# A change to a kernel

A Trainium2 kernel in Tile for eight cores. Each change is traced through the code before it is run; then its result is given, and at the end why.

## The reference

~~~python
import numpy as np
import jax
import jax.numpy as jnp
def _softmax(x, axis=-1):
    return jax.nn.softmax(x, axis=axis)
def _gelu(x):
    return jax.nn.gelu(x, approximate=True)
def _silu(x):
    return jax.nn.silu(x)
def _sigmoid(x):
    return jax.nn.sigmoid(x)
def _layernorm(x, axis=-1, eps=1e-05):
    m = jnp.mean(x, axis=axis, keepdims=True)
    v = jnp.var(x, axis=axis, keepdims=True)
    return (x - m) / jnp.sqrt(v + eps)
def _scatter_add(tgt, idx, src, axis=0):
    return tgt.at[idx].add(src)
def _segment_sum(src, seg, n):
    return jax.ops.segment_sum(src, seg, n)
kernel_name = 'mk_rec_standalone_d1_rec_r8_2b2dd8'
def setup_float32(seed: int=0):
    np.random.seed(seed)
    _w = jnp.asarray
    def _rec_inputs():
        import jax
        import jax.numpy as jnp
        _rk = jax.random.key(0)
        r_features = jax.random.uniform(jax.random.fold_in(_rk, 1), (1024, 2, 5128), jnp.float32, 0.0, 1)
        r_stm = 0.00782532 + 1.00527 * jax.random.normal(jax.random.fold_in(_rk, 2), (1024, 2, 1), jnp.float32)
        return (r_features, r_stm)
    r_features, r_stm = _rec_inputs()
    def _L0_rec_setup():
        import jax, jax.numpy as jnp
        import numpy as np
        B, P, NUM_FEATURES, M = (512, 2, 5128, 512)
        key = jax.random.key(0)
        ks = jax.random.split(key, 8)
        return {'features': jax.random.uniform(ks[0], (B, P, NUM_FEATURES), dtype=jnp.float32), 'stm': jax.random.normal(ks[1], (B, P, 1), dtype=jnp.float32), 'W_ft': jax.random.normal(ks[2], (M, NUM_FEATURES), dtype=jnp.float32) * 0.01, 'b_ft': jax.random.normal(ks[3], (M,), dtype=jnp.float32) * 0.01, 'W1': jax.random.normal(ks[4], (32, 2 * M), dtype=jnp.float32) * 0.05, 'b1': jax.random.normal(ks[5], (32,), dtype=jnp.float32) * 0.05, 'W2': jax.random.normal(ks[6], (1, 32), dtype=jnp.float32) * 0.1, 'b2': jax.random.normal(ks[7], (1,), dtype=jnp.float32) * 0.1}
    _L0_rec_all = _L0_rec_setup()
    _L0_rec_in = {k: v for k, v in _L0_rec_all.items() if k in ('W_ft', 'b_ft', 'W1', 'b1', 'W2', 'b2')}
    del _L0_rec_all
    return {'r_features': r_features, 'r_stm': r_stm, 'L0_rec_W_ft': _L0_rec_in['W_ft'], 'L0_rec_b_ft': _L0_rec_in['b_ft'], 'L0_rec_W1': _L0_rec_in['W1'], 'L0_rec_b1': _L0_rec_in['b1'], 'L0_rec_W2': _L0_rec_in['W2'], 'L0_rec_b2': _L0_rec_in['b2']}
def reference_float32(r_features, r_stm, L0_rec_W_ft, L0_rec_b_ft, L0_rec_W1, L0_rec_b1, L0_rec_W2, L0_rec_b2):
    import jax
    import jax.numpy as jnp
    def _L0_rec_ref(features, stm, W_ft, b_ft, W1, b1, W2, b2):
        import jax, jax.numpy as jnp
        import numpy as np
        B, P, NUM_FEATURES, M = (512, 2, 5128, 512)
        w = jnp.einsum('bpf,mf->bpm', features, W_ft) + b_ft
        accumulator = stm * w
        l1_x = jnp.clip(accumulator, 0.0, 1.0).reshape(features.shape[0], -1)
        l2_x = jnp.clip(l1_x @ W1.T + b1, 0.0, 1.0)
        return l2_x @ W2.T + b2
    y = _L0_rec_ref(r_features, r_stm, L0_rec_W_ft, L0_rec_b_ft, L0_rec_W1, L0_rec_b1, L0_rec_W2, L0_rec_b2)
    return y
_drawn_inputs = setup_float32
def setup_float32(seed=0):
    import zlib
    import numpy as np
    out = dict(_drawn_inputs(seed))
    spreads = {}
    factors = {'L0_rec_b_ft': 2.797}
    for name, (base, spread) in spreads.items():
        noise = np.random.default_rng([zlib.crc32(name.encode()), seed]).standard_normal(out[name].shape)
        drawn = base * np.exp(spread * noise) if base else spread * noise
        out[name] = jnp.asarray(drawn.astype(out[name].dtype))
    for name, factor in factors.items():
        out[name] = (out[name] * factor).astype(out[name].dtype)
    return out
def setup_inputs():
    return {k: jnp.asarray(v).astype(jnp.bfloat16) for k, v in setup_float32(0).items()}
def reference(**inputs):
    out = reference_float32(**{k: v.astype(jnp.float32) for k, v in inputs.items()})
    return jax.tree.map(lambda v: v.astype(jnp.bfloat16), out)
~~~

## The kernel

This version passes the check below.

~~~python
import contextlib
from concourse import bass, mybir
from concourse.replica_groups import get_hbm_peer
ALU = mybir.AluOpType
AF = mybir.ActivationFunctionType
BF = mybir.dt.bfloat16
F32 = mybir.dt.float32
ET = mybir.EngineType
HALF = 256
K = 2564
KS = 256
KREM = 4
BLK = 64
KN = KS + KREM
KQ = (K - KN) // 4
CHUNKS = (4, 5)
WPARTS = ((0, 1), (1, 1), (2, 1), (3, 1)), ((0, 2), (2, 2))
def input_shard_spec():
    pair = ("core_a", "core_b")
    return {"r_features": (pair, None, "hbm"), "r_stm": (pair, None, None), "L0_rec_W_ft": (None, "hbm")}
def kernel(tc, ins, outs):
    nc = tc.nc
    F = ins["r_features"][:, :, :].rearrange("b p k -> (b p) k")
    W = ins["L0_rec_W_ft"]
    Wg = W[:, :].rearrange("(g r) k -> r g k", r=32)
    W1 = ins["L0_rec_W1"]
    with tc.sbuf_pool(name="sb", bufs=1) as sb, tc.psum_pool(name="ps", bufs=1) as ps:
        accs = [ps.tile([128, 2, HALF], F32, name=f"accs{h}") for h in range(2)]
        acck = [ps.tile([128, HALF], F32, name=f"acck{m}") for m in range(4)]
        tps = [ps.tile([128, HALF], F32, name=f"tps{i}") for i in range(2)]
        cols = [slice(0, 192), slice(192, 256)]
        last_k = [acck[3][:, 0:192], tps[1][:, 0:64]]
        warm = sb.tile([128, 512], BF, name="warm")
        ident = sb.tile([128, 128], BF, name="ident")
        wn = sb.tile([128, 4, KN], BF, name="wn")
        fn = sb.tile([128, 4, KN], BF, name="fn")
        wnr = sb.tile([128, 2, 2, 2, 32], BF, name="wnr")
        fnr = sb.tile([128, 2, 128], BF, name="fnr")
        wnT = [[sb.tile([128, 256], BF, name=f"wnT{h}_{k}") for k in range(2)] for h in range(2)]
        fnT = [sb.tile([128, 2, 256], BF, name=f"fnT{k}") for k in range(2)]
        XF, XW, TF, TW = [], [], [], []
        for c, nb in enumerate(CHUNKS):
            spans = [(b, min(2, nb - b)) for b in range(0, nb, 2)]
            XF.append([sb.tile([128, 8, nb * BLK], BF, name=f"xf{c}_{h}") for h in range(2)])
            XW.append({(m, t): sb.tile([128, 4 * t, nb * BLK], BF, name=f"xw{c}_{m}") for m, t in WPARTS[c]})
            TF.append([[(b, n, sb.tile([128, n, 256, 2], BF, name=f"tf{c}_{h}_{b}"))
                        for b, n in (((0, 1), (1, 1), (2, 2)) if (c, h) == (0, 1) else spans)] for h in range(2)])
            TW.append([[(b, n, sb.tile([128, n, 128, 2], BF, name=f"tw{c}_{m}_{b}")) for b, n in (spans if c == 0 and m < 3 or m == 0 else [(0, nb)])] for m in range(4)])
        bias = sb.tile([128, 4], BF, name="bias")
        biasf = sb.tile([128, 4], F32, name="biasf")
        trf = sb.tile([128, 256], BF, name="trf")
        trw = sb.tile([128, 256], BF, name="trw")
        TS = [sb.tile([128, n, 256, 2], BF, name=f"ts{b}") for b, n, _ in TF[1][1]]
        x1 = sb.tile([128, 8, 32], BF, name="x1")
        t1 = sb.tile([128, 8, 32], BF, name="t1")
        stmb = sb.tile([128, HALF], BF, name="stmb")
        b1r = sb.tile([1, 32], BF, name="b1r")
        ones = sb.tile([1, 128], BF, name="ones")
        scr = sb.tile([1, 128], BF, name="scr")
        w2b = sb.tile([128, 33], BF, name="w2b")
        send = sb.tile([128, 4, HALF], BF, name="send")
        recvs = [sb.tile([128, HALF], BF, name=f"recvs{i}") for i in range(2)]
        recv = sb.tile([128, 4, HALF], BF, name="recv")
        z = [sb.tile([128, HALF], F32, name=f"z{m}") for m in range(4)]
        u = [send[:, 0, :]] + [sb.tile([128, HALF], BF, name=f"u{m}")[:] for m in range(1, 4)]
        l1x = [sb.tile([128, HALF], BF, name=f"l1x{m}") for m in range(4)]
        l2 = sb.tile([128, 33], BF, name="l2")
        prod = sb.tile([128, 33], BF, name="prod")
        col = sb.tile([128, 32], BF, name="col")
        mine = sb.tile([128, 32], BF, name="mine")
        every = sb.tile([4, 8, 32], BF, name="every")
        l1ps = tps[0][:, 0:32]
        order = {ET.PE, ET.DVE, ET.SP, ET.Activation}
        with (
            contextlib.ExitStack() as stack,
            nc.allow_non_contiguous_dma(reason="small parameter loads"),
        ):
            stack.enter_context(tc.manual_schedule(engines=order))
            nc.vector.memset(warm[:], 0.0)
            nc.gpsimd.memset(ident[:], 1.0)
            nc.gpsimd.affine_select(out=ident[:], in_=ident[:], compare_op=ALU.is_equal, fill=0.0, base=0,
                                    pattern=[[-1, 128]], channel_multiplier=1)
            nc.vector.memset(fnr[:], 0.0)
            nc.vector.memset(wnr[:], 0.0)
            def load_w(eng, c, part, c0, n, qs=range(4)):
                m, t = part
                for q in qs:
                    s = KN + KQ * q + c0
                    eng.dma_start(out=XW[c][part][32 * q:32 * q + 32, :, :], in_=Wg[:, 4 * m:4 * (m + t), s:s + n])
            def load_f(c, h, c0, n):
                src = F[bass.ds(offs[h], HALF), :].rearrange("(g r) k -> r g k", r=32)
                for q in range(4):
                    s = KN + KQ * q + c0
                    nc.sync.dma_start(out=XF[c][h][32 * q:32 * q + 32, :, :], in_=src[:, :, s:s + n])
            def natural(x):
                return x[:, 0:KN].rearrange("(t p) k -> p t k", p=128)
            for t in range(2):
                nc.scalar.dma_start(out=fn[:, 2 * t:2 * t + 2, 0:KN], in_=natural(F[256 * t:256 * t + 256, :]))
            for eng, t in ((nc.gpsimd, 0), (nc.scalar, 2)):
                eng.dma_start(out=wn[:, t:t + 2, 0:KN], in_=natural(W[128 * t:128 * t + 256, :]))
            vpar = nc.vector.snap(nc.vector.partition_id() % 2)
            slots = [nc.vector.snap(256 - vpar * 256), nc.vector.snap(vpar * 256)]
            gslots = [nc.vector.snap(64 - vpar * 64), nc.vector.snap(vpar * 64)]
            n = CHUNKS[0] * BLK
            par = nc.sync.snap(nc.sync.partition_id() % 2)
            offs = [nc.sync.snap(HALF - par * HALF), nc.sync.snap(par * HALF)]
            load_w(nc.scalar, 0, (0, 1), 0, n, (2, 3))
            nc.scalar.copy(scr[:], ident[0:1, :])
            for part in WPARTS[0]:
                load_w(nc.gpsimd, 0, part, 0, n, (0, 1))
                if part[0] == 0:
                    for t, x in ((ones, 1.0), (l2, 1.0), (col, 0.0)):
                        nc.gpsimd.memset(t[:], x)
            nc.gpsimd.dma_start(out=bias[:], in_=ins["L0_rec_b_ft"][:].rearrange("(m p) -> p m", p=128))
            load_f(0, 0, 0, n)
            for part in WPARTS[0][1:]:
                load_w(nc.sync, 0, part, 0, n, (2, 3))
            load_f(0, 1, 0, n)
            c0, n = n, CHUNKS[1] * BLK
            load_f(1, 0, c0, n)
            stm = ins["r_stm"][:, :, :].rearrange("b p o -> o (b p)")
            for part in WPARTS[1]:
                load_w(nc.sync, 1, part, c0, n)
                if part[0] == 0:
                    nc.sync.dma_start(out=stmb[:], in_=stm[:, bass.ds(offs[1], HALF)].to_broadcast([128, HALF]))
            load_f(1, 1, c0, n)
            nc.sync.dma_start(out=b1r[:], in_=ins["L0_rec_b1"][:].unsqueeze(0))
            nc.sync.dma_start(out=w2b[:, 0:32], in_=ins["L0_rec_W2"][:, :].to_broadcast([128, 32]))
            nc.sync.dma_start(out=w2b[:, 32:33], in_=ins["L0_rec_b2"][:].unsqueeze(1).to_broadcast([128, 1]))
            started = [set(), set()]
            def mm_s(m, lhsT, rhs):
                h = m // 2
                nc.tensor.matmul(accs[h][:, m % 2, :], lhsT=lhsT, rhs=rhs, start=not started[0] & {h}, stop=False, skip_group_check=True)
                started[0].add(h)
            def mm_k(m, lhsT, rhs, last=False):
                if m == 3:
                    for acc, c in zip(last_k, cols):
                        nc.tensor.matmul(acc, lhsT=lhsT, rhs=rhs[:, c], start=m not in started[1], stop=last, skip_group_check=True)
                    started[1].add(m)
                    return
                nc.tensor.matmul(acck[m][:], lhsT=lhsT, rhs=rhs, start=m not in started[1], stop=last, skip_group_check=True)
                started[1].add(m)
            def flip_pe(banks, src, h, dsts):
                for kt in range(2):
                    off = 256 * kt if len(banks) == 1 else 0
                    out = banks[kt % len(banks)].bitcast(BF)[:, off:off + 256]
                    for t in range(2):
                        nc.tensor.transpose(out[:, 128 * t:128 * t + 128], src[:, 2 * h + t, 128 * kt:128 * kt + 128], ident[:])
                    if len(banks) == 2:
                        nc.vector.tensor_copy(dsts[kt], out)
                if len(banks) == 1:
                    for kt in range(2):
                        nc.vector.tensor_copy(dsts[kt], banks[0].bitcast(BF)[:, 256 * kt:256 * kt + 256])
            def flip_w(banks, h):
                flip_pe(banks, wn, h, [t[:] for t in wnT[h]])
            def flip_f(banks, h):
                flip_pe(banks, fn, h, [t[:].rearrange("p s r -> p (s r)")[:, bass.ds(slots[h], 256)] for t in fnT])
            def flip_rem(bank, src, t):
                nc.tensor.transpose(bank.bitcast(BF)[:, 128 * t:128 * t + 128],
                                    src[:, t], ident[:])
            def spread_f(h):
                nc.vector.tensor_copy(fnr[:, :, bass.ds(gslots[h], 64)].rearrange("p i (g k) -> p i g k", g=2)[:, :, :, 0:KREM],
                                      fn[:, 2 * h:2 * h + 2, KS:KN].unsqueeze(2).to_broadcast([128, 2, 2, KREM]))
            def idle(n):
                for i in range(n):
                    nc.tensor.matmul(acck[3][:], lhsT=warm[:, 0:128], rhs=warm[:, 0:256], start=True, stop=True)
            def flip(dst, src, b, n):
                s = src[:, :, b * BLK:(b + n) * BLK].bitcast(F32).rearrange("p g (b r) -> p b g r", b=n)
                d = dst[:].rearrange("p b n two -> p b (n two)").bitcast(F32).rearrange("p b (g r) -> p b g r", r=32)
                nc.vector.transpose(d, s)
            def mm_nat(mm, h, m):
                for kt in range(2):
                    mm(m, wnT[m // 2][kt][:, 128 * (m % 2):128 * (m % 2) + 128], fnT[kt][:, h, :])
            def flips_w(c, m, spans=slice(None)):
                (first, t), = [p for p in WPARTS[c] if p[0] <= m < p[0] + p[1]]
                flips(TW[c][m][spans], XW[c][first, t][:, 4 * (m - first):4 * (m - first) + 4, :])
            def flips(dst, src):
                for b, n, t in dst:
                    flip(t, src, b, n)
            for h in range(2):
                nc.vector.memset(fnT[0][0:1].rearrange("p s r -> p (s r)")[:, bass.ds(slots[h], 2)], 0.0)
            idle(9)
            for h in range(2):
                spread_f(h)
            flip_f([t[:] for t in acck[0:2]], 0)
            flip_f([t[:] for t in acck[2:4]], 1)
            for i in range(2):
                nc.scalar.copy(wnr[:, i, :, :, 0:KREM], wn[:, i:4:2, KS:KN].unsqueeze(1).to_broadcast([128, 2, 2, KREM]))
            flip_w([t[:] for t in tps], 0)
            flip_w([accs[1][:].rearrange("p a b -> p (a b)")], 1)
            for m in range(2):
                mm_nat(mm_k, 1, m)
            for i in range(2):
                flip_rem(tps[0][:, 0:128], wnr[:].rearrange("p i f g k -> p i (f g k)"), i)
            for i in range(2):
                flip_rem(tps[0][:, 128:256], fnr, i)
            nc.scalar.copy(trw[:], tps[0][:].bitcast(BF)[:, 0:256])
            nc.scalar.copy(trf[:], tps[0][:].bitcast(BF)[:, 256:512])
            for m in range(2, 4):
                mm_nat(mm_k, 1, m)
            for m in range(4):
                mm_nat(mm_s, 0, m)
            def block(tiles, b):
                return next(t[:, b - b0] for b0, n, t in tiles if b0 <= b < b0 + n)
            def bulk(mm, c, h, ms, end=False, scaled=False, blocks=None):
                for m in ms:
                    for b in blocks or range(CHUNKS[c]):
                        tf = TS[b // 2][:, b % 2] if scaled else block(TF[c][h], b)
                        tw = block(TW[c][m], b)
                        for e in range(2):
                            kw = {"last": True} if end and (b + 1, e) == (CHUNKS[c], 1) else {}
                            mm(m, tw[:, :, e], tf[:, :, e], **kw)
            def rem(mm, m, q):
                lo, hi = 32 * q, 32 * q + KREM
                mm(m, trw[lo:hi, 128 * (m % 2):128 * (m % 2) + 128], trf[lo:hi, :])
            flips_w(0, 0)
            flips(TF[0][0], XF[0][0])
            for m in range(1, 4):
                flips_w(0, m)
            flips(TF[0][1], XF[0][1])
            for i in range(2):
                rem(mm_s, i, 0)
                rem(mm_s, 2 + i, 1)
                rem(mm_k, i, 2)
                rem(mm_k, 2 + i, 3)
            bulk(mm_s, 0, 0, range(4))
            for b in range(CHUNKS[0]):
                bulk(mm_k, 0, 1, range(4), blocks=(b,))
            flips(TF[1][0], XF[1][0])
            nc.vector.memset(every[:, 0, 0:2], 0.0)
            cc = stack.enter_context(tc.collective(replica_groups=[list(range(8))], shared_outs=[recv[:], every[:]], sems=2))
            got, done = cc.sems
            nc.gpsimd.tensor_copy(x1[:, 0, 0:2], TF[1][0][0][2][:, 0, 0, :])
            for q in range(4):
                nc.gpsimd.dma_start(out=x1[32 * q:32 * q + 32, :, :], in_=W1[:, :].rearrange("j (t f) -> j t f", t=8)[:, :, 32 * q:32 * q + 32])
            for m in range(2):
                flips_w(1, m)
            nc.scalar.copy(biasf[:], bias[:])
            nc.vector.scalar_tensor_tensor(acck[2][:], acck[2][:], biasf[:, 2:3], stmb[:], op0=ALU.add, op1=ALU.mult)
            flips_w(1, 2)
            for acc, c in zip(last_k, cols):
                nc.vector.scalar_tensor_tensor(acc, acc, biasf[:, 3:4], stmb[:, c], op0=ALU.add, op1=ALU.mult)
            flips_w(1, 3)
            nc.vector.transpose(t1[:].rearrange("p t j -> p (t j)"), x1[:].rearrange("p t j -> p (t j)"))
            flips(TF[1][1], XF[1][1])
            for (b, n, tf), ts in zip(TF[1][1], TS):
                eng = nc.vector if n == 2 else nc.gpsimd
                eng.tensor_tensor(ts[:], tf[:], stmb[:].unsqueeze(1).unsqueeze(3).to_broadcast([128, n, 256, 2]), op=ALU.mult)
            for h in range(2):
                bulk(mm_s, 1, 0, (2 * h, 2 * h + 1))
                nc.scalar.copy(send[:, 2 * h:2 * h + 2, :], accs[h][:, :, :])
            for arm in tc.SwitchCoreId([ET.Pool], n=128):
                peer = get_hbm_peer(arm.pa)
                cc.remote_dma(recv[:], send[:], remote_sem=got, pid=peer.peer_pid, routing_id=peer.peer_routing_id,
                              dma_engine_mask=peer.peer_dma_mask)
            def l1mm(m, last=False):
                for p in range(2):
                    nc.tensor.matmul(l1ps, lhsT=l1x[m][:].rearrange("f (b p) -> f p b", p=2)[:, p, :], rhs=t1[:, 4 * p + m, :],
                                     start=False, stop=last and p == 1)
            def clip(out, x):
                nc.vector.tensor_scalar(out, x, 0.0, 1.0, op0=ALU.max, op1=ALU.min)
            for m in (1, 0, 2):
                bulk(mm_k, 1, 1, (m,), end=True, scaled=m > 1)
                if m == 1:
                    cc.wait_inc(got, 16, acquire=[recv[:]], expected_ns=5000)
                    for i in (1, 0):
                        nc.gpsimd.tensor_tensor(recvs[i][:], recv[:, 2 + i, :], stmb[:], op=ALU.mult)
                    for acc, c in zip(last_k, cols):
                        nc.vector.tensor_tensor(acc, acc, recvs[1][:, c], op=ALU.add)
                if m < 2:
                    nc.vector.scalar_tensor_tensor(z[m][:], acck[m][:], biasf[:, m:m + 1], recv[:, m, :], op0=ALU.add, op1=ALU.add)
            nc.gpsimd.tensor_tensor(u[0], z[0][:], stmb[:], op=ALU.mult)
            nc.vector.tensor_tensor(u[1], z[1][:], stmb[:], op=ALU.mult)
            nc.vector.tensor_tensor(u[2], acck[2][:], recvs[0][:], op=ALU.add)
            clip(l1x[1][:], u[1])
            clip(l1x[2][:], u[2])
            clip(l1x[0][:], u[0])
            for i, (acc, c) in enumerate(zip(last_k, cols)):
                for b in range(CHUNKS[1]):
                    tw = block(TW[1][3], b)
                    for e in range(2):
                        nc.tensor.matmul(acc, lhsT=tw[:, :, e], rhs=TS[b // 2][:, b % 2, c, e], start=False,
                                         stop=(b + 1, e) == (CHUNKS[1], 1), skip_group_check=True)
                clip(l1x[3][:, c], acc)
            nc.tensor.matmul(l1ps, lhsT=ones[:], rhs=b1r[:], start=True, stop=False)
            for m in (1, 2, 0, 3):
                l1mm(m, last=m == 3)
            nc.vector.tensor_scalar(l2[:, 0:32], l1ps, 0.0, 1.0, op0=ALU.max, op1=ALU.min)
            nc.vector.scalar_tensor_tensor(prod[:], l2[:], 1.0, w2b[:], op0=ALU.mult, op1=ALU.mult, accum_out=col[:, 0:1])
            nc.vector.transpose(mine[:], col[:])
            rows = mine[:].rearrange("(q r) f -> q r f", r=32)[:, 0]
            cc.remote_dma_broadcast_einops(every[:], rows, remote_sem=done, repeat="R p f -> S p R f")
            cc.wait_inc(done, 16, acquire=[every[:]])
        nc.sync.dma_start(out=outs[0][:, :].flatten().rearrange("(r q f) -> q r f", r=8, q=4), in_=every[:])
~~~

## The check

Each version is built for the chip and then run in the instruction-level simulator with its race detector on. The run must end, and the outputs must be finite and agree with the reference within bounds. A version can fail by a data race, a semaphore race, a deadlock, NaN or inf, wrong values, a read of memory that it has not written, or a refusal by the build. The simulator fills memory that was never written with NaN and refuses most reads of bytes that still belong to an earlier tile. Tile gives a tile its slot at its first write; tiles of one tag take their slots in the order in which the code first writes them, while other ready work may be reordered; a deadlock over slots is found when the kernel is built.

## Change 1, to the kernel above

~~~diff
--- before.py
+++ after.py
@@ -106,17 +106,12 @@
             offs = [nc.sync.snap(HALF - par * HALF), nc.sync.snap(par * HALF)]
             load_w(nc.scalar, 0, (0, 1), 0, n, (2, 3))
             nc.scalar.copy(scr[:], ident[0:1, :])
-            for part in WPARTS[0]:
-                load_w(nc.gpsimd, 0, part, 0, n, (0, 1))
-                if part[0] == 0:
-                    for t, x in ((ones, 1.0), (l2, 1.0), (col, 0.0)):
-                        nc.gpsimd.memset(t[:], x)
-            nc.gpsimd.dma_start(out=bias[:], in_=ins["L0_rec_b_ft"][:].rearrange("(m p) -> p m", p=128))
+            load_w(nc.gpsimd, 0, WPARTS[0][0], 0, n, (0, 1))
             load_f(0, 0, 0, n)
             for part in WPARTS[0][1:]:
                 load_w(nc.sync, 0, part, 0, n, (2, 3))
             load_f(0, 1, 0, n)
-            c0, n = n, CHUNKS[1] * BLK
+            c0, n_a, n = n, n, CHUNKS[1] * BLK
             load_f(1, 0, c0, n)
             stm = ins["r_stm"][:, :, :].rearrange("b p o -> o (b p)")
             for part in WPARTS[1]:
@@ -183,6 +178,12 @@
             for h in range(2):
                 spread_f(h)
             flip_f([t[:] for t in acck[0:2]], 0)
+            nc.gpsimd.tensor_copy(XW[0][1, 1][0:64, 0, 0:2], fnr[0:64, 0, 0:2])
+            for t, x in ((ones, 1.0), (l2, 1.0), (col, 0.0)):
+                nc.gpsimd.memset(t[:], x)
+            for part in WPARTS[0][1:]:
+                load_w(nc.gpsimd, 0, part, 0, n_a, (0, 1))
+            nc.gpsimd.dma_start(out=bias[:], in_=ins["L0_rec_b_ft"][:].rearrange("(m p) -> p m", p=128))
             flip_f([t[:] for t in acck[2:4]], 1)
             for i in range(2):
                 nc.scalar.copy(wnr[:, i, :, :, 0:KREM], wn[:, i:4:2, KS:KN].unsqueeze(1).to_broadcast([128, 2, 2, KREM]))
~~~

### Trace

1. Hunks in order.
 - Hunk 1a: the Pool loop over `WPARTS[0]` with quarters (0, 1), the three memsets of `ones`, `l2`, `col`, and the `bias` DMA leave their early place. Only `load_w(nc.gpsimd, 0, WPARTS[0][0], 0, n, (0, 1))` stays there. Buffers: `XW[0][0, 1]`, partitions 0-63.
 - Hunk 1b: `c0, n = n, ...` becomes `c0, n_a, n = n, n, CHUNKS[1] * BLK`.
 - Hunk 2: after `flip_f([t[:] for t in acck[0:2]], 0)` come a new Pool `tensor_copy` from `fnr[0:64, 0, 0:2]` to `XW[0][1, 1][0:64, 0, 0:2]`, then the memsets, the loads of parts 1 to 3 for quarters 0 and 1, and the `bias` DMA.
 - No PSUM bank, explicit semaphore, tag or tile shape changes.

2. Names and values. At hunk 1b the old `n` is `CHUNKS[0] * BLK` = 4 * 64 = 256. The right side is evaluated first, so `c0` = 256, `n_a` = 256, `n` = 5 * 64 = 320. The following `load_f(1, 0, c0, n)` and `load_w(nc.sync, 1, part, c0, n)` get 256 and 320 as before. Is `n_a` rebound before hunk 2? The functions between have their own parameters, and `idle(n)` and `flip(..., n)` bind locals. Nothing assigns `n_a`, so the late loads use 256 columns, which is the last dim of `XW[0]` tiles (`nb * BLK` = 256).

3. Does the new loop variable leak harm a closure? The hunk rebinds `t`, `x` and `part` in `kernel`. `flips_w` binds its own `t` by unpacking, `flip_pe` has its own loop `t`, `natural(x)` and `clip(out, x)` have parameters, and the comprehensions have their own scope. The later `for t in ...` forms rebind before use. No reader sees a stale `t`.

4. Coverage of chunk 0 of W. Part (0, 1): quarters 2, 3 on scalar, 0, 1 on Pool early. Parts (1, 1), (2, 1), (3, 1): quarters 2, 3 by `load_w(nc.sync, 0, part, 0, n, (2, 3))` while `n` is still 256, and quarters 0, 1 by the late Pool loop over `WPARTS[0][1:]`. Trip one, q = 0: s = 260 + 576 * 0 + 0 = 260, rows `Wg[:, 4:8, 260:516]` to `XW[0][1, 1][0:32]`. Middle trip, part (2, 1), q = 1: s = 836, `Wg[:, 8:12, 836:1092]` to partitions 32-63. Last trip, part (3, 1), q = 1: s = 836, `Wg[:, 12:16, 836:1092]`. All 128 partitions of the four tiles are filled, with the same source ranges as before.

5. The new copy's operands. `XW[0][1, 1]` means the dict key (1, 1), which `WPARTS[0]` contains. That tile is [128, 4, 256], so `[0:64, 0, 0:2]` is [64, 2]. `fnr` is [128, 2, 128], so `fnr[0:64, 0, 0:2]` is also [64, 2]. Both are bf16 in SBUF, start at partition 0 and at element 0 of the row, and step one row in dim 0. GpSimd may run `tensor_copy`, and the Trainium skill's GPSIMD Engine Reference bars it only from PSUM, which is not involved. Legal.

6. Are the read bytes written? `nc.vector.memset(fnr[:], 0.0)` covers the whole tile first. `spread_f(0)` and `spread_f(1)` then write the windows at `gslots[h]`, one of which begins at 0 and the other at 64, depending on the core's parity. The copy follows both in the code, so each read byte is either a memset zero or a value of `fn`, whose columns KS to KN-1 were loaded by the scalar DMAs. Finite, and defined on both parities. The dynamic offset makes the exact window unknown at build, but Tile records the accesses to the tile and orders the read behind its writers.

7. Does the copy leave wrong bytes in `XW[0][1, 1]`? It writes partitions 0-63, columns 0-1 of group 0. The DMAs that follow write partitions 0-31 and 32-63 over all groups and 256 columns, so both overlap the copy and come after it in the traced order. Could a DMA land before the copy? Pool is not in `order = {ET.PE, ET.DVE, ET.SP, ET.Activation}`, so ready Pool work may be reordered; yet each of these two DMAs has a write-after-write dependence on the copy, which Tile turns into an order. The GPSIMD page's warning about Q7 cores is about a following instruction that does not wait on the producer's completion; here the dependence supplies that wait. The DMA data is the final content, and `flips_w(0, 1)` reads after it.

8. Does the copy collide with the sync loads of the same tile? Those write `[32 * q : 32 * q + 32]` for q = 2, 3, that is partitions 64-127; the copy touches 0-63. Disjoint bytes. If the tracking were coarser, the copy would only wait for SP DMAs traced earlier, which wait on nothing from Pool. No race and no cycle there.

9. Parts (2, 1) and (3, 1) have no gating copy. Their DMAs are first writes of partitions 0-63, so running earlier or later than the copy is harmless. `flips_w(0, 2)` and `flips_w(0, 3)` are traced afterwards and wait for them.

10. Deadlock. The copy waits for DVE's `spread_f`, which wait for the scalar-queue `fn` DMAs and the DVE memsets. Does any of that wait on moved Pool work? DVE's work before it is memsets and slot registers. The PE's `flip_f` needs `ident`, made by the first two Pool instructions, still in front. The ACT copy `nc.scalar.copy(scr[:], ident[0:1, :])` needs `ident` only. The first DVE instruction needing a moved load is `flips_w(0, 1)`, well after `spread_f`. So edges go DVE `spread_f` to Pool copy to DMA to DVE flip, forward in each ordered queue. Even a strictly ordered Pool queue closes no cycle.

11. Memsets and `bias`. `ones` is first read by `nc.tensor.matmul(l1ps, lhsT=ones[:], ...)` near the end. `l2` column 32 is first read by `prod`; columns 0-31 are rewritten by the DVE clip after the memset in trace order. `col` has column 0 written by `accum_out` and the rest read by `nc.vector.transpose(mine[:], col[:])`. `bias` is first read by `nc.scalar.copy(biasf[:], bias[:])`, after the collective opens. All four writers still precede those reads in the code, so Tile's dependences carry over.

12. Slots and space. Every tile has its own name with `bufs=1`, and no tile or shape is added. The first write of `XW[0][1, 1]` moves from a Pool DMA to an SP DMA, with no earlier holder to release. No slot wait arises.

13. Semaphores. The number of Pool DMAs is unchanged (two for each of four parts, plus `bias`), and one Pool copy is added. `got` and `done` are untouched; `x1` and the remote DMAs come later in the code. The semaphores for the new order come from Tile, and no hand-written count depends on the moved block.

14. Weighing. No fault was found. The riskiest new access is the Pool write into `XW[0][1, 1][0:64, 0, 0:2]`, which would corrupt weights if a load passed it. The closing line is `load_w(nc.gpsimd, 0, part, 0, n_a, (0, 1))`, traced after it and overwriting all those bytes under a tracked dependence. It acts only as a delay for part 1's load. The forecast is a pass.

Verdict before the run: it passes the check (chance of passing: 91 in 100).

### Result

The version passed the check.

## Why change 1 passed

A near version gave wrong values:

~~~text
AssertionError: relative error 2.621223e-01 > 2e-2
assert 0.2621223271720214 < 0.02
~~~

From that version to this one:

~~~diff
--- before.py
+++ after.py
@@ -179,5 +179,5 @@
                 spread_f(h)
             flip_f([t[:] for t in acck[0:2]], 0)
-            nc.gpsimd.tensor_copy(XW[0][1, 1][:, 0, 0:2], fnr[:, 0, 0:2])
+            nc.gpsimd.tensor_copy(XW[0][1, 1][0:64, 0, 0:2], fnr[0:64, 0, 0:2])
             for t, x in ((ones, 1.0), (l2, 1.0), (col, 0.0)):
                 nc.gpsimd.memset(t[:], x)
~~~

The place that could break is the new Pool write into `XW[0][1, 1]`. It is harmless only if every byte it writes is loaded with weights afterwards. That tile is filled by two loops. `load_w(nc.sync, 0, part, 0, n, (2, 3))` fills partitions 64-127 and stands before the copy. `load_w(nc.gpsimd, 0, part, 0, n_a, (0, 1))` fills partitions 0-63 and stands after it. The range `[0:64, 0, 0:2]` keeps the copy inside the half that is still to be loaded, and Tile orders each Pool load behind it.

The near version copied `[:, 0, 0:2]`. Traced after the SP loads, it replaced group 0, columns 0-1, in partitions 64-127, and nothing reloaded them. The bytes came from `fnr`, whose columns 0-1 `spread_f` fills with features, so features stood in place of small weights. `flips_w(0, 1)` carried them into the matmuls. The values are finite and every access is ordered, so the message is only `relative error 2.621223e-01 > 2e-2`.

The deciding rule comes from the code: the later write stays. Before the change no copy touched the tile.

On a chip. No chip run of this version is shown, and a pass in the simulator leaves that open.

The trace in hindsight. The forecast was right. Steps 7 and 8 decided it: the copy's partitions 0-63 are overwritten by both later Pool loads, and partitions 64-127, loaded earlier by SP, are disjoint from it. Step 4's recount holds: `KQ` is 576, so the two starts are 260 and 836, and the parts cover all 128 partitions. The run settles that the moved memsets, `bias` load and `n_a` work in the simulator. The near run confirms that the partition bound is what matters.

To carry over. When a dummy copy is added to delay a load, check that the loads traced after it rewrite every byte it writes, especially where other queues have already filled part of the same tile.
